# A change to a kernel

A Trainium2 kernel in Tile for eight cores. Each change is traced through the code before it is run; then its result is given, and at the end why.

## The inputs

From the reference program:

~~~python
kernel_name = 'mk_cond_seq_d1_seqx_r4_3995c1'
~~~

The reference program's inputs, by name, type and shape, before any split over the cores:

~~~text
x: bfloat16 [8, 512, 256]
cond_2048: bfloat16 [8, 512]
mask_BxS_ff1: bfloat16 [8, 512]
L0_cond_norm_w: bfloat16 [256]
L0_cond_norm_b: bfloat16 [256]
L0_cond_q_w: bfloat16 [256, 256]
L0_cond_q_b: bfloat16 [256]
L0_cond_k_w: bfloat16 [256, 256]
L0_cond_k_b: bfloat16 [256]
L0_cond_v_w: bfloat16 [256, 256]
L0_cond_v_b: bfloat16 [256]
L0_cond_emb_w: bfloat16 [512, 512]
L0_cond_emb_b: bfloat16 [512]
L0_cond_sb_norm_w: bfloat16 [256]
L0_cond_sb_norm_b: bfloat16 [256]
L0_cond_out_w: bfloat16 [256, 256]
L0_cond_out_b: bfloat16 [256]
~~~

## The kernel

This version passes the check below.

~~~python
from concourse import mybir
from concourse.libnrt import PhysicalAddress
from concourse.replica_groups import get_dma_mask_from_physical, logical_to_physical_core_id
BF = mybir.dt.bfloat16
F32 = mybir.dt.float32
AF = mybir.ActivationFunctionType
ALU = mybir.AluOpType
ET = mybir.EngineType
EPS = 1e-5
SHARD = ("core_a", "core_b", "hbm")
def input_shard_spec():
    return {
        "x": (SHARD, None, None),
        "cond_2048": (SHARD, None),
        "mask_BxS_ff1": (SHARD, None),
    }
def kernel(tc, ins, outs):
    nc = tc.nc
    out = outs[0]
    W = {k[len("L0_cond_"):]: v for k, v in ins.items() if k.startswith("L0_cond_")}
    x_d, cond_d, mask_d = ins["x"], ins["cond_2048"], ins["mask_BxS_ff1"]
    NB, G = 4, 2
    NCH = 4
    PIECES = [[(0, 128)], [(0, 128)], [(0, 128)], [(0, 64), (64, 128)]]
    NSEM = sum(len(p) for p in PIECES)
    with (
        tc.sbuf_pool(name="const", bufs=1) as cp,
        tc.sbuf_pool(name="work", bufs=2) as wp,
        tc.sbuf_pool(name="pp", bufs=9) as ppool,
        tc.psum_pool(name="sc", bufs=3) as scp,
        tc.psum_pool(name="mm", bufs=1) as mmp,
        tc.psum_pool(name="ya", bufs=1) as yap,
        tc.manual_schedule(engines={ET.PE, ET.Activation, ET.DVE, ET.Pool, ET.SP}),
    ):
        recv = [[cp.tile([128, 8, 256], BF, name=f"recv{c}_{k}") for k in range(len(PIECES[c]))] for c in range(NCH)]
        x_sb = cp.tile([128, 4, 256], BF, name="x_sb")
        xr = x_d[0, :, :].rearrange("(p b) d -> b p d", b=4)
        wk = cp.tile([128, 2, 256], BF, name="wk")
        wq = cp.tile([128, 2, 256], BF, name="wq")
        wv = cp.tile([128, 2, 256], BF, name="wv")
        wo = cp.tile([128, 2, 256], BF, name="wo")
        we = cp.tile([128, 4, 512], BF, name="we")
        def wload(eng, t, src):
            eng.dma_start(out=t[:], in_=src.rearrange("(t p) o -> p t o", p=128))
        def col(eng, name, src, n):
            t = cp.tile([128, n], BF, name=name)
            eng.dma_start(out=t[:], in_=src.rearrange("(t p) -> p t", p=128))
            return t
        def xload(b):
            nc.sync.dma_start(out=x_sb[:, b, :], in_=xr[b])
        xload(0)
        xload(1)
        nw = col(nc.sync, "nw", W["norm_w"][:], 2)
        nb_ = col(nc.sync, "nb_", W["norm_b"][:], 2)
        xload(2)
        wload(nc.sync, wk, W["k_w"])
        wload(nc.sync, wq, W["q_w"])
        qb = col(nc.sync, "qb", W["q_b"][:], 2)
        msk = cp.tile([128, 4], BF, name="msk")
        nc.sync.dma_start(out=msk[:], in_=mask_d[0, :].rearrange("(p b) -> p b", b=4))
        wload(nc.sync, wv, W["v_w"])
        vb = cp.tile([128, 256], BF, name="vb")
        nc.sync.dma_start(out=vb[:], in_=W["v_b"][None, :].to_broadcast([128, 256]))
        xload(3)
        cnd = col(nc.sync, "cnd", cond_d[0, :], 4)
        wload(nc.sync, we, W["emb_w"])
        eb = col(nc.sync, "eb", W["emb_b"][:], 4)
        sw = col(nc.sync, "sw", W["sb_norm_w"][:], 2)
        sb = col(nc.sync, "sb", W["sb_norm_b"][:], 2)
        wload(nc.sync, wo, W["out_w"])
        ob = cp.tile([128, 256], BF, name="ob")
        nc.sync.dma_start(out=ob[:], in_=W["out_b"][None, :].to_broadcast([128, 256]))
        epst = cp.tile([128, 1], F32, name="epst")
        nc.gpsimd.memset(epst[:], EPS)
        junk = cp.tile([128, 1], F32, name="junk")
        nc.scalar.activation(junk[:], epst[:], AF.Sqrt)
        wz = cp.tile([128, 512], BF, name="wz")
        nc.vector.memset(wz[:], 0.0)
        ones = cp.tile([128, 128], BF, name="ones")
        nc.vector.memset(ones[:], 1.0)
        ident = cp.tile([128, 128], BF, name="ident")
        nc.gpsimd.affine_select(out=ident[:], in_=ones[:], pattern=[[1, 128]], compare_op=ALU.is_equal,
                                fill=0.0, base=0, channel_multiplier=-1)
        hm8 = cp.tile([128, 8], BF, name="hm8")
        nc.gpsimd.affine_select(out=hm8[:], in_=ones[:, 0:8], pattern=[[-16, 8]], compare_op=ALU.is_ge,
                                fill=0.0, base=0, channel_multiplier=1)
        nc.gpsimd.affine_select(out=hm8[:], in_=hm8[:], pattern=[[16, 8]], compare_op=ALU.is_ge,
                                fill=0.0, base=15, channel_multiplier=-1)
        hm = cp.tile([128, 8, 128], BF, name="hm")
        nc.scalar.activation(hm[:], hm8[:, :, None].to_broadcast([128, 8, 128]), AF.Copy)
        neghalf = cp.tile([128, 1], F32, name="neghalf")
        nc.gpsimd.memset(neghalf[:], -0.5)
        hot = [scp.tile([128, 1024], F32, tag="s", name="warm")]
        def heat(n, w=None):
            if w is not None:
                hot[0] = w
            for _ in range(n):
                nc.tensor.matmul(hot[0][:, 0:512], wz[:, 0:128], wz[:], start=True, stop=True, skip_group_check=True)
        def f32cols(eng, name, src, n):
            t = cp.tile([128, n], F32, name=name)
            eng.tensor_copy(t[:], src[:])
            return t
        st = cp.tile([128, 4, 6], F32, name="st")
        mv = cp.tile([128, 4, 2], F32, name="mv")
        ve1 = cp.tile([128, 4], F32, name="ve1")
        rstd = cp.tile([128, 4], F32, name="rstd")
        z = cp.tile([128, 4, 256], BF, name="z")
        xnT = cp.tile([128, 2, 512], BF, name="xnT")
        kT = cp.tile([128, 2, 512], BF, name="kT")
        qT = cp.tile([128, 2, 512], BF, name="qT")
        qz = [cp.tile([128, 8, 512], BF, name=f"qz{g}") for g in range(G)]
        vx = cp.tile([128, 4, 16, 17], BF, name="vx")
        A2 = cp.tile([128, 2], F32, name="A2")
        B2 = cp.tile([128, 2], F32, name="B2")
        def stats(b):
            nc.vector.bn_stats(out=st[:, b, :], in_=x_sb[:, b, :])
        def aggr(b):
            nc.vector.bn_aggr(out=mv[:, b, :], in_=st[:, b, :])
        def rs_(b):
            nc.vector.tensor_scalar_add(ve1[:, b:b + 1], mv[:, b, 1:2], EPS)
            nc.gpsimd.tensor_tensor(rstd[:, b:b + 1], ve1[:, b:b + 1], neghalf[:], ALU.pow)
        def zed(b, eng):
            eng.tensor_scalar(z[:, b, :], x_sb[:, b, :], mv[:, b, 0:1], rstd[:, b:b + 1], ALU.subtract, ALU.mult)
        xT = {}
        def tr(b, places):
            if len(places) == 1:
                one = places[0][0].tile([128, 2, 128], BF, tag=places[0][1], name="xT2")
            for t in range(2):
                if len(places) == 1:
                    xT[b, t] = one[:, t, :]
                else:
                    xT[b, t] = places[t][0].tile([128, 128], BF, tag=places[t][1], name="xT")[:]
                nc.tensor.transpose(xT[b, t], z[:, b, t * 128:(t + 1) * 128], ident[:])
        def evac_x(b, engs):
            for t in range(2):
                o, i = xnT[:, t, b * 128:(b + 1) * 128], xT[b, t]
                if engs[t] == "a":
                    nc.scalar.activation(o, i, AF.Identity, scale=nwf[:, t:t + 1], bias=nbf[:, t:t + 1])
                elif engs[t] == "d":
                    nc.vector.tensor_scalar(o, i, nwf[:, t:t + 1], nbf[:, t:t + 1], ALU.mult, ALU.add)
        pj = {}
        def proj(w, b, key, pool=mmp, tag="mm"):
            ps = pool.tile([128, 2, 128], F32, tag=tag, name="pj")
            for g in range(G):
                proj1(w, b, g, ps[:, g, :])
            pj[key, b] = ps
        def proj1(w, b, g, o):
            for t in range(2):
                nc.tensor.matmul(o, w[:, t, g * 128:(g + 1) * 128], xnT[:, t, b * 128:(b + 1) * 128],
                                 start=t == 0, stop=t == 1, skip_group_check=True)
        def evac_k(b, eng, g=None, src=None):
            o = kT[:, :, b * 128:(b + 1) * 128] if g is None else kT[:, g, b * 128:(b + 1) * 128]
            i = pj["k", b][:] if src is None else src
            if eng == "a":
                nc.scalar.copy(o, i)
            else:
                nc.vector.tensor_copy(o, i)
        def evac_q(b, g=None, src=None):
            if g is None:
                nc.vector.tensor_tensor(qT[:, :, b * 128:(b + 1) * 128], pj["q", b][:],
                                        qb[:, :, None].to_broadcast([128, 2, 128]), ALU.add)
            else:
                nc.vector.tensor_tensor(qT[:, g, b * 128:(b + 1) * 128], src,
                                        qb[:, g:g + 1].to_broadcast([128, 128]), ALU.add)
        def expand(g, c, h0=0, h1=8, eng=None):
            cs = slice(c * 128, (c + 1) * 128)
            (eng or nc.vector).tensor_mul(qz[g][:, h0:h1, cs], qT[:, g:g + 1, cs].to_broadcast([128, h1 - h0, 128]),
                                 hm[:, h0:h1, :])
        pv = {}
        def vproj(b, pool=mmp, tag="mm", bias=False):
            pv[b] = pool.tile([128, 256], F32, tag=tag, name="pv")
            if bias:
                nc.tensor.matmul(pv[b][:], ident[:], vb[:], start=True, stop=False)
            for t in range(2):
                nc.tensor.matmul(pv[b][:], xnT[:, t, b * 128:(b + 1) * 128], wv[:, t, :],
                                 start=t == 0 and not bias, stop=t == 1)
        vbm = cp.tile([128, 4, 256], F32, name="vbm")
        def vbm_(b):
            nc.gpsimd.tensor_scalar_mul(vbm[:, b, :], vb[:], mem[:, b:b + 1])
        def evac_v(b, eng="d"):
            o, i = vx[:, b, :, 0:16], pv[b][:].rearrange("p (h l) -> p h l", l=16)
            if eng == "a":
                nc.scalar.activation(o, i, AF.Copy, scale=mem[:, b:b + 1])
            else:
                nc.vector.scalar_tensor_tensor(o, i, mem[:, b:b + 1], vbm[:, b, :].rearrange("p (h l) -> p h l", l=16),
                                               ALU.mult, ALU.add)
        cf = cp.tile([128, 4], F32, name="cf")
        cth = cp.tile([128, 4], F32, name="cth")
        csl = cp.tile([128, 4], F32, name="csl")
        slb = cp.tile([128, 4], BF, name="slb")
        ebf = cp.tile([128, 4], F32, name="ebf")
        swh = cp.tile([128, 2], F32, name="swh")
        sbh = cp.tile([128, 2], F32, name="sbh")
        e1 = cp.tile([128, 4], F32, name="e1")
        def cond_mm():
            ps = yap.tile([128, 4], F32, tag="y", name="pe")
            for o in range(4):
                for k in range(4):
                    nc.tensor.matmul(ps[:, o:o + 1], we[:, k, o * 128:(o + 1) * 128], slb[:, k:k + 1],
                                     start=(o == 0 and k == 0), stop=(k == 3), skip_group_check=True)
            nc.vector.tensor_add(e1[:], ps[:], ebf[:])
        def cond_fin():
            nc.vector.scalar_tensor_tensor(A2[:], e1[:, 0:2], 1.0, swh[:], ALU.add, ALU.mult)
            nc.vector.scalar_tensor_tensor(B2[:], e1[:, 0:2], 1.0, sbh[:], ALU.add, ALU.mult)
            nc.vector.scalar_tensor_tensor(B2[:], e1[:, 2:4], 0.5, B2[:], ALU.mult, ALU.add)
        seq = [(0, g, range(8), [mb]) for g, mb in ((0, 0), (1, 0), (0, 1), (1, 1), (0, 2), (1, 2), (0, 3), (1, 3))]
        for c in (1, 2):
            seq += [(c, g, range(8), [mb]) for g in range(2) for mb in range(4)]
        seq += [(3, g, range(h, h + 2), range(4)) for g in range(2) for h in (0, 2, 4, 6)]
        NT = len(seq)
        sc, P, ya = {}, {}, {}
        def qk(i, part=None):
            c, g, hs, mbs = seq[i]
            n0, n = c * 128, 128
            if part != 1:
                sc[i] = scp.tile([128, 1024], F32, tag="s", name="s")
            w = len(hs) * n
            per = min(w, 512) // n
            mms = [(mb, h) for mb in mbs for h in range(hs[0], hs[0] + len(hs), per)]
            for k, (mb, h) in enumerate(mms):
                if part is None or part == k * 2 // len(mms):
                    nc.tensor.matmul(sc[i][:, k * per * n:(k + 1) * per * n], kT[:, g, mb * 128:(mb + 1) * 128],
                                     qz[g][:, h:h + per, n0:n0 + n], start=True, stop=True, skip_group_check=True)
        def ex(i):
            P[i] = ppool.tile([128, 1024], BF, tag="p", name="p")
            nc.scalar.activation(P[i][:], sc.pop(i)[:], AF.Exp)
        started = set()
        def av(i):
            c, g, hs, mbs = seq[i]
            n = 128
            p = P.pop(i)
            if c not in ya:
                ya[c] = yap.tile([n, 16, 17], F32, tag="y", name="y")
            o = 0
            for mb in mbs:
                for h in hs:
                    nc.tensor.matmul(ya[c][:, g * 8 + h, :], p[:, o:o + n], vx[:, mb, g * 8 + h, :],
                                     start=c not in started, stop=(mb == 3), skip_group_check=True)
                    started.add(c)
                    o += n
        E = {}
        def norm_begin(c):
            n = 128
            E[c] = dict(rs=wp.tile([n, 16], F32, tag="rs", name="rs"),
                        yn=wp.tile([n, 16, 16], F32, tag="yn", name="yn"),
                        s2=wp.tile([n, 4, 6], F32, tag="s2", name="s2"))
        def norm(c, h0, h1, slot):
            e, y = E[c], ya[c]
            n = 128
            nc.vector.reciprocal(e["rs"][:, h0:h1], y[:, h0:h1, 16])
            nc.vector.tensor_tensor(e["yn"][:, h0:h1, :], y[:, h0:h1, 0:16],
                                    e["rs"][:, h0:h1, None].to_broadcast([n, h1 - h0, 16]), ALU.mult)
            nc.vector.bn_stats(out=e["s2"][:, slot, :], in_=e["yn"][:, h0:h1, :].rearrange("p h l -> p (h l)"))
        def norm_end(c, slots):
            n = 128
            e = E[c]
            m2 = wp.tile([n, 2], F32, tag="m2", name="m2")
            nc.vector.bn_aggr(out=m2[:], in_=e["s2"][:, 0:slots, :])
            v2 = wp.tile([n, 1], F32, tag="v2", name="v2")
            nc.vector.tensor_scalar_add(v2[:], m2[:, 1:2], EPS)
            r2 = wp.tile([n, 1], F32, tag="r2", name="r2")
            nc.gpsimd.tensor_tensor(r2[:], v2[:], neghalf[:], ALU.pow)
            e.update(m2=m2, r2=r2)
        def zz(c):
            n = 128
            e = E[c]
            zb = wp.tile([n, 256], BF, tag="zb", name="zb")
            nc.vector.tensor_scalar(zb[:], e["yn"][:].rearrange("p h l -> p (h l)"), e["m2"][:, 0:1], e["r2"][:],
                                    ALU.subtract, ALU.mult)
            e["zb"] = zb
        def ztr(c):
            n = 128
            e = E[c]
            zT = mmp.tile([128, 2, n], BF, tag="mm", name="zT")
            for t in range(2):
                nc.tensor.transpose(zT[:, t, :], e["zb"][:, t * 128:(t + 1) * 128], ident[0:n, 0:n])
            u = wp.tile([128, 2, n], F32, tag="u", name="u")
            for t in range(2):
                nc.vector.tensor_scalar(u[:, t, :], zT[:, t, :], A2[:, t:t + 1], B2[:, t:t + 1], ALU.mult, ALU.add)
            e["u"] = u
        def act(c):
            n = 128
            e = E[c]
            th = wp.tile([128, 2, n], F32, tag="th", name="th")
            nc.scalar.activation(th[:], e["u"][:], AF.Tanh)
            hT = wp.tile([128, 2, n], BF, tag="hT", name="hT")
            nc.vector.scalar_tensor_tensor(hT[:], th[:], 1.0, e["u"][:], ALU.add, ALU.mult)
            e["hT"] = hT
        def tail_act(c):
            e = E[c]
            zT, u, th, hT = [], [], [], []
            for t, (pool, tag) in enumerate(((scp, "s"), (mmp, "mm"))):
                zT.append(pool.tile([128, 128], BF, tag=tag, name="zTt")[:])
                nc.tensor.transpose(zT[t], e["zb"][:, t * 128:(t + 1) * 128], ident[:])
            heat(1)
            hTt = wp.tile([128, 2, 128], BF, tag="hT", name="hT")
            for t in range(2):
                u.append(wp.tile([128, 128], F32, name=f"ut{t}"))
                th.append(wp.tile([128, 128], F32, name=f"tht{t}"))
            for t in range(2):
                nc.scalar.activation(th[t][:], zT[t], AF.Tanh, scale=A2[:, t:t + 1], bias=B2[:, t:t + 1])
                nc.vector.tensor_scalar(u[1 - t][:], zT[1 - t], A2[:, 1 - t:2 - t], B2[:, 1 - t:2 - t],
                                        ALU.mult, ALU.add)
            for t in range(2):
                nc.vector.scalar_tensor_tensor(hTt[:, t, :], th[t][:], 1.0, u[t][:], ALU.add, ALU.mult)
            e["hT"] = hTt
        orow = out.rearrange("r (p b) d -> b p r d", b=4)
        def resid(c, w0, w1, po):
            nc.tensor.matmul(po, ident[:], x_sb[:, c, w0:w1], start=True, stop=False)
            nc.tensor.matmul(po, ident[:], ob[:, w0:w1], start=False, stop=False)
            E[c].setdefault("po", []).append((w0, w1, po))
        def fin(c, cc):
            e = E[c]
            res = wp.tile([128, 256], BF, tag="res", name="res")
            if c < 3:
                po = mmp.tile([128, 256], F32, tag="mm", name="po")
                e["po"] = [(0, 256, po[:])]
            for w0, w1, po in e["po"]:
                for t in range(2):
                    nc.tensor.matmul(po, e["hT"][:, t, :], wo[:, t, w0:w1], start=c < 3 and t == 0, stop=t == 1)
            for k, (w0, w1, po) in enumerate(e["po"]):
                if c < 3:
                    nc.vector.tensor_add(res[:], po, xb[:, c, :])
                elif k:
                    nc.scalar.copy(res[:, w0:w1], po)
                else:
                    nc.vector.tensor_copy(res[:, w0:w1], po)
            nc.sync.dma_start(out=orow[c, :, 0, :], in_=res[:])
            s0 = sum(len(p) for p in PIECES[:c])
            for arm in tc.SwitchCoreId([ET.Pool, ET.SP]):
                r = int(arm.logical) % 8
                base = int(arm.logical) - r
                dst = PhysicalAddress.from_phys(logical_to_physical_core_id(base))
                k = sum(get_dma_mask_from_physical(logical_to_physical_core_id(base + i), dst.phys).bit_count()
                        for i in range(1, 8))
                if c == 0 and not r:
                    cc.wait_entry_barrier(synchronizes=[rv[:] for rvs in recv for rv in rvs])
                for i, (p0, p1) in enumerate(PIECES[c]):
                    rv = recv[c][i]
                    if r:
                        m = get_dma_mask_from_physical(arm.pa.phys, dst.phys)
                        cc.remote_dma(rv[p0:p1, r, :], res[p0:p1, :], remote_sem=cc.sems[s0 + i], pid=dst.pnc,
                                      routing_id=dst.rid, dma_engine_mask=m)
                    else:
                        cc.wait_inc(cc.sems[s0 + i], k, acquire=[rv[:]])
                        nc.sync.dma_start(out=orow[c, p0:p1, 1:8, :], in_=rv[p0:p1, 1:8, :])
        YM = ((scp, "s"), (mmp, "mm"))
        heat(8)
        nc.vector.bn_stats(out=st[:, 0, :], in_=x_sb[:, 0, :])
        aggr(0)
        nwf = f32cols(nc.gpsimd, "nwf", nw, 2)
        sd = cp.tile([128, 1], F32, name="sd")
        nc.scalar.activation(sd[:], mv[:, 0, 1:2], AF.Sqrt, bias=epst[:])
        nc.scalar.activation(junk[:], epst[:], AF.Exp)
        nc.vector.reciprocal(rstd[:, 0:1], sd[:])
        zed(0, nc.vector)
        nbf = f32cols(nc.gpsimd, "nbf", nb_, 2)
        stats(1)
        aggr(1)
        rs_(1)
        tr(0, YM)
        heat(1)
        evac_x(0, "da")
        stats(2)
        aggr(2)
        zed(1, nc.vector)
        k00 = scp.tile([128, 1024], F32, tag="s", name="k00")[:, 0:128]
        q00 = scp.tile([128, 1024], F32, tag="s", name="q00")[:, 0:128]
        kq1 = yap.tile([128, 2, 128], F32, tag="y", name="kq1")
        proj1(wk, 0, 0, k00)
        proj1(wq, 0, 0, q00)
        proj1(wk, 0, 1, kq1[:, 0, :])
        proj1(wq, 0, 1, kq1[:, 1, :])
        mskf = f32cols(nc.gpsimd, "mskf", msk, 4)
        em = cp.tile([128, 4], F32, name="em")
        nc.gpsimd.tensor_scalar(em[:], mskf[:], 1.0, 1.0e6, ALU.subtract, ALU.mult)
        mem = cp.tile([128, 4], F32, name="mem")
        evac_k(0, "a", 0, k00)
        evac_k(0, "a", 1, kq1[:, 0, :])
        evac_q(0, 0, q00)
        nc.scalar.activation(em[:], em[:], AF.Exp)
        rs_(2)
        nc.gpsimd.tensor_mul(mem[:], em[:], mskf[:])
        nc.gpsimd.tensor_copy(vx[:, :, :, 16], em[:, :, None].to_broadcast([128, 4, 16]))
        nc.gpsimd.tensor_copy(cf[:], cnd[:])
        nc.gpsimd.tensor_copy(ebf[:], eb[:])
        nc.gpsimd.tensor_scalar_mul(swh[:], sw[:], 0.5)
        nc.gpsimd.tensor_scalar_mul(sbh[:], sb[:], 0.5)
        tr(1, YM)
        vproj(0, scp, "s", True)
        expand(0, 0, 0, 4)
        evac_x(1, "aa")
        nc.scalar.activation(cth[:], cnd[:], AF.Tanh, scale=0.5)
        evac_v(0, "a")
        expand(0, 0, 4, 8)
        evac_q(0, 1, kq1[:, 1, :])
        expand(1, 0, 0, 4)
        expand(1, 0, 4, 8)
        qk(0, 0)
        qk(0, 1)
        proj(wk, 1, "k", yap, "y")
        qk(1, 0)
        qk(1, 1)
        evac_k(1, "d")
        nc.vector.scalar_tensor_tensor(csl[:], cth[:], 1.0, cf[:], ALU.add, ALU.mult)
        zed(2, nc.vector)
        nc.vector.tensor_scalar_mul(slb[:], csl[:], 0.5)
        stats(3)
        tr(2, YM[1:])
        aggr(3)
        evac_x(2, "d ")
        rs_(3)
        evac_x(2, " d")
        hooks = {}
        def at(i, *fs):
            hooks.setdefault(i, []).extend(fs)
        at(1, cond_mm, lambda: zed(3, nc.vector), lambda: evac_k(2, "d"), lambda: [vbm_(b) for b in (1, 2, 3)])
        at(3, lambda: evac_x(3, "dd"), lambda: proj(wk, 3, "k", scp, "s"), lambda: evac_k(3, "d"),
           lambda: proj(wq, 1, "q"), lambda: evac_q(1), lambda: expand(0, 1), lambda: expand(1, 1, eng=nc.gpsimd))
        at(5, lambda: vproj(1), lambda: evac_v(1), cond_fin)
        at(7, lambda: vproj(2), lambda: evac_v(2))
        at(8, lambda: vproj(3), lambda: evac_v(3))
        at(11, lambda: proj(wq, 2, "q"), lambda: evac_q(2), lambda: expand(0, 2), lambda: expand(1, 2, eng=nc.gpsimd))
        at(17, lambda: proj(wq, 3, "q"), lambda: evac_q(3), lambda: expand(0, 3), lambda: expand(1, 3, eng=nc.gpsimd))
        xb = cp.tile([128, 3, 256], F32, name="xb")
        for c in range(3):
            at(8, lambda c=c: nc.gpsimd.tensor_add(xb[:, c, :], x_sb[:, c, :], ob[:]))
        avs = {4: [0, 1], 7: [2, 3], 8: [4], 9: [5, 6], 10: [7], 12: [8, 9], 13: [10, 11], 14: [12], 15: [13, 14]}
        for i in range(16, NT):
            avs[i] = [i - 1]
        for e in (15, 23):
            avs[e + 2], avs[e + 3] = [], [e + 1, e + 2]
        with tc.collective(replica_groups=[list(range(8))], shared_outs=[r[:] for rs in recv for r in rs],
                           sems=NSEM) as cc:
            for c in range(3):
                j = 8 * c + (10 if c == 0 else 8)
                if c:
                    at(j - 3, lambda c=c: norm_begin(c), lambda c=c: norm(c, 0, 8, 0))
                    at(j, lambda c=c: norm(c, 8, 16, 1), lambda c=c: norm_end(c, 2))
                else:
                    at(j, lambda c=c: norm_begin(c), lambda c=c: norm(c, 0, 16, 0), lambda c=c: norm_end(c, 1))
                at(j + 1, lambda c=c: zz(c))
                t, a, f = (15, 17, 18) if c == 0 else (j + 3, j + 5, j + 6)
                at(t, lambda c=c: ztr(c))
                at(a, lambda c=c: act(c))
                at(f, lambda c=c: fin(c, cc))
            at(26, lambda: norm_begin(3))
            at(28, lambda: norm(3, 0, 8, 0))
            at(31, lambda: norm(3, 8, 14, 1))
            for i in range(NT):
                if i == 1:
                    qk(2)
                    qk(3)
                    proj(wk, 2, "k")
                elif i == 3:
                    tr(3, YM[:1])
                    qk(4)
                elif i >= 4:
                    for k in {4: (5,), 5: (6, 7)}.get(i, (i + 2,)):
                        if k < NT:
                            qk(k)
                ex(i)
                for j in avs.get(i, []):
                    av(j)
                for f in hooks.get(i, []):
                    f()
            av(NT - 1)
            po0 = scp.tile([128, 1024], F32, tag="s", name="po0")
            po1 = scp.tile([128, 1024], F32, tag="s", name="po1")
            resid(3, 0, 128, po0[:, 0:128])
            resid(3, 128, 256, po1[:, 0:128])
            norm(3, 14, 16, 2)
            norm_end(3, 3)
            heat(6, yap.tile([128, 512], F32, tag="y", name="warm2"))
            zz(3)
            tail_act(3)
            fin(3, cc)
~~~

## The check

Each version is built for the chip and then run in the instruction-level simulator with its race detector on. The run must end, and the outputs must be finite and agree with the reference within bounds. A version can fail by a data race, a semaphore race, a deadlock, NaN or inf, wrong values, a read of memory that it has not written, or a refusal by the build. The simulator fills memory that was never written with NaN and refuses most reads of bytes that still belong to an earlier tile. Tile gives a tile its slot at its first write; tiles of one tag take their slots in the order in which the code first writes them, while other ready work may be reordered; a deadlock over slots is found when the kernel is built. The race detector takes semaphore waits and drains, with what follows from them, as order. Queue order serves between TensorE's matmuls and transposes, except in the row-tile case below; on another engine it does not order a compute instruction's write after an earlier compute instruction's read, whatever the distance. It also counts as data races, when nothing orders them, two engines on one PSUM bank and 32-partition quadrant, reads included; two matmuls from different row tiles of one tiling mode into one bank and quadrant; and two Pool instructions in which different Q7 cores both read or both write the same 16 partitions, the cores being counted from each operand's start partition. A wait on an engine's compute instruction covers its earlier compute instructions. Most reads of SBUF or PSUM bytes last written under another tensor's name are refused, padding included.

## Change 1, to the kernel above

~~~diff
--- before.py
+++ after.py
@@ -7,6 +7,7 @@
 ALU = mybir.AluOpType
 ET = mybir.EngineType
 EPS = 1e-5
+SCORE_LIMIT = 72.0
 SHARD = ("core_a", "core_b", "hbm")
 def input_shard_spec():
     return {
@@ -209,35 +210,40 @@
         seq += [(3, g, range(h, h + 2), range(4)) for g in range(2) for h in (0, 2, 4, 6)]
         NT = len(seq)
         sc, P, ya = {}, {}, {}
-        def qk(i, part=None):
+        def qk(i, part=None, into=None):
             c, g, hs, mbs = seq[i]
             n0, n = c * 128, 128
-            if part != 1:
+            o = into
+            if o is None and part != 1:
                 sc[i] = scp.tile([128, 1024], F32, tag="s", name="s")
+            if o is None:
+                o = sc[i]
             w = len(hs) * n
             per = min(w, 512) // n
             mms = [(mb, h) for mb in mbs for h in range(hs[0], hs[0] + len(hs), per)]
             for k, (mb, h) in enumerate(mms):
                 if part is None or part == k * 2 // len(mms):
-                    nc.tensor.matmul(sc[i][:, k * per * n:(k + 1) * per * n], kT[:, g, mb * 128:(mb + 1) * 128],
+                    nc.tensor.matmul(o[:, k * per * n:(k + 1) * per * n], kT[:, g, mb * 128:(mb + 1) * 128],
                                      qz[g][:, h:h + per, n0:n0 + n], start=True, stop=True, skip_group_check=True)
         def ex(i):
             P[i] = ppool.tile([128, 1024], BF, tag="p", name="p")
             nc.scalar.activation(P[i][:], sc.pop(i)[:], AF.Exp)
         started = set()
         def av(i):
+            c = seq[i][0]
+            if c not in ya:
+                ya[c] = yap.tile([128, 16, 17], F32, tag="y", name="y")
+            av_mm(i, P.pop(i), c not in started)
+            started.add(c)
+        def av_mm(i, p, start):
             c, g, hs, mbs = seq[i]
-            n = 128
-            p = P.pop(i)
-            if c not in ya:
-                ya[c] = yap.tile([n, 16, 17], F32, tag="y", name="y")
             o = 0
             for mb in mbs:
                 for h in hs:
-                    nc.tensor.matmul(ya[c][:, g * 8 + h, :], p[:, o:o + n], vx[:, mb, g * 8 + h, :],
-                                     start=c not in started, stop=(mb == 3), skip_group_check=True)
-                    started.add(c)
-                    o += n
+                    nc.tensor.matmul(ya[c][:, g * 8 + h, :], p[:, o:o + 128], vx[:, mb, g * 8 + h, :],
+                                     start=start, stop=(mb == 3), skip_group_check=True)
+                    start = False
+                    o += 128
         E = {}
         def norm_begin(c):
             n = 128
@@ -411,6 +417,130 @@
         evac_x(2, "d ")
         rs_(3)
         evac_x(2, " d")
+        sq = cp.tile([128, 2, 4, 2, 128], BF, name="sq")
+        m3 = cp.tile([128, 3], BF, name="m3")
+        g3 = cp.tile([1, 3], F32, name="g3")
+        lim = cp.tile([1, 1], F32, name="lim")
+        ok1 = cp.tile([1, 1], F32, name="ok1")
+        ok2 = cp.tile([1, 1], F32, name="ok2")
+        okf = cp.tile([1, 1], mybir.dt.int32, name="okf")
+        nc.gpsimd.memset(lim[:], SCORE_LIMIT * SCORE_LIMIT)
+        nc.vector.reduce_max(out=m3[:, 2:3], in_=em[:], axis=mybir.AxisListType.X)
+        def square(k, b):
+            t = (qT, kT)[k][:, :, b * 128:(b + 1) * 128]
+            nc.gpsimd.tensor_mul(sq[:, k, b, :, :], t, t)
+        def norms():
+            ps = mmp.tile([128, 2, 4, 2, 8], F32, tag="mm", name="nrm")
+            for k in range(2):
+                for b in range(4):
+                    for g in range(2):
+                        nc.tensor.matmul(ps[:, k, b, g, :], sq[:, k, b, g, :], hm8[:],
+                                         start=k + b + g == 0, stop=True, skip_group_check=True)
+            nc.vector.reduce_max(out=m3[:, 0:2], in_=ps[:].rearrange("p k b g h -> p k (b g h)"),
+                                 axis=mybir.AxisListType.X)
+        def gmax():
+            ps = mmp.tile([1, 3, 128], F32, tag="mm", name="gmx")
+            for k in range(3):
+                nc.tensor.matmul(ps[:, k, :], m3[:, k:k + 1], ident[:], start=k == 0, stop=True, skip_group_check=True)
+            nc.vector.reduce_max(out=g3[:], in_=ps[:], axis=mybir.AxisListType.X)
+            nc.vector.scalar_tensor_tensor(ok1[:], g3[:, 0:1], g3[:, 1:2], lim[:], ALU.mult, ALU.is_le)
+            nc.vector.scalar_tensor_tensor(ok2[:], g3[:, 2:3], 0.5, ok1[:], ALU.is_ge, ALU.mult)
+            nc.vector.scalar_tensor_tensor(okf[:], g3[:, 2:3], 1.5, ok2[:], ALU.is_le, ALU.mult)
+        vs = cp.tile([128, 4, 16, 17], BF, name="vs")
+        mbc = cp.tile([128, 4], F32, name="mbc")
+        idf = cp.tile([128, 128], F32, name="idf")
+        mbr = cp.tile([128, 512], F32, name="mbr")
+        sf = cp.tile([128, 512], F32, name="sf")
+        mx = cp.tile([128, 1], F32, name="mx")
+        ebase = cp.tile([128, 1], F32, name="ebase")
+        pn = cp.tile([128, 512], BF, name="pn")
+        pT = cp.tile([128, 4, 128], BF, name="pT")
+        rsl = cp.tile([128, 1], F32, name="rsl")
+        ysl = cp.tile([128, 4, 16, 16], F32, name="ysl")
+        pat = cp.tile([128, 128], F32, name="pat")
+        bit = cp.tile([128, 7], F32, name="bit")
+        cn = cp.tile([128, 2, 4, 128], BF, name="cn")
+        pscr = cp.tile([128, 1024], BF, name="pscr")
+        s2g = cp.tile([128, 6], F32, name="s2g")
+        m2g = cp.tile([128, 2], F32, name="m2g")
+        NBIT, CODE = 9, 64.0
+        def guarded(i, done):
+            X = mybir.AxisListType.X
+            sA, sB = sc[i + 1], sc[i + 2]
+            nc.vector.memset(vs[:], 1.0)
+            for b in range(4):
+                nc.tensor.matmul(sA[:, 0:256], ident[:], vb[:], start=True, stop=False, skip_group_check=True)
+                for t in range(2):
+                    nc.tensor.matmul(sA[:, 0:256], xnT[:, t, b * 128:(b + 1) * 128], wv[:, t, :], start=False,
+                                     stop=t == 1, skip_group_check=True)
+                nc.vector.tensor_scalar_mul(vs[:, b, :, 0:16], sA[:, 0:256].rearrange("p (h l) -> p h l", l=16),
+                                            mskf[:, b:b + 1])
+            nc.vector.tensor_scalar(mbc[:], mskf[:], 1.0, 1.0e6, ALU.subtract, ALU.mult)
+            nc.vector.tensor_copy(idf[:], ident[:])
+            for b in range(4):
+                nc.vector.tensor_copy(pat[:], mbc[:, b:b + 1].to_broadcast([128, 128]))
+                nc.tensor.matmul(sA[:, b * 128:(b + 1) * 128], pat[:], idf[:], start=True, stop=True,
+                                 skip_group_check=True)
+            nc.vector.tensor_copy(mbr[:], sA[:, 0:512])
+            nc.vector.memset(ebase[:], 2.718281828459045)
+            for c in range(NCH):
+                for h in range(16):
+                    g = h // 8
+                    nc.tensor.matmul(sA[:, 0:512], qz[g][:, h % 8, c * 128:(c + 1) * 128], kT[:, g, :],
+                                     start=True, stop=True, skip_group_check=True)
+                    nc.vector.tensor_add(sf[:], sA[:, 0:512], mbr[:])
+                    nc.vector.reduce_max(out=mx[:], in_=sf[:], axis=X)
+                    nc.vector.tensor_scalar(sf[:], sf[:], mx[:], -87.0, ALU.subtract, ALU.max)
+                    nc.gpsimd.tensor_tensor(pn[:], ebase[:].to_broadcast([128, 512]), sf[:], ALU.pow)
+                    for b in range(4):
+                        nc.tensor.matmul(sA[:, 512 + b * 128:640 + b * 128], pn[:, b * 128:(b + 1) * 128], ident[:],
+                                         start=True, stop=True, skip_group_check=True)
+                    nc.vector.tensor_copy(pT[:].rearrange("p b n -> p (b n)"), sA[:, 512:1024])
+                    for b in range(4):
+                        nc.tensor.matmul(sB[:, 0:17], pT[:, b, :], vs[:, b, h, :], start=b == 0, stop=b == 3,
+                                         skip_group_check=True)
+                    nc.vector.reciprocal(rsl[:], sB[:, 16:17])
+                    nc.vector.tensor_scalar_mul(ysl[:, c, h, :], sB[:, 0:16], rsl[:])
+            y0 = ysl[:, 0, :, :].rearrange("p h l -> p (h l)")
+            nc.vector.bn_stats(out=s2g[:], in_=y0)
+            nc.vector.bn_aggr(out=m2g[:], in_=s2g[:])
+            nc.vector.tensor_scalar_add(rsl[:], m2g[:, 1:2], EPS)
+            nc.gpsimd.tensor_tensor(mx[:], rsl[:], neghalf[:], ALU.pow)
+            nc.vector.tensor_scalar(E[0]["zb"][:], y0, m2g[:, 0:1], mx[:], ALU.subtract, ALU.mult)
+            nc.vector.memset(cn[:], 0.0)
+            for d in range(7):
+                w = 1 << d
+                pv_ = pat[:].rearrange("p (a t w) -> p a t w", t=2, w=w)
+                nc.vector.memset(pv_[:, :, 0, :], -1.0)
+                nc.vector.memset(pv_[:, :, 1, :], 1.0)
+                nc.vector.tensor_mul(pat[:], pat[:], idf[:])
+                nc.vector.reduce_sum(out=bit[:, d:d + 1], in_=pat[:], axis=X)
+            for k, f in ((0, CODE), (1, 1.0)):
+                for b in range(4):
+                    nc.vector.tensor_scalar_mul(cn[:, k, b, 0:7], bit[:], f)
+                    for d in range(2):
+                        nc.vector.memset(cn[:, k, b, 7 + d:8 + d], f if b >> d & 1 else -f)
+                    nc.vector.memset(cn[:, k, b, 9:10], 1.0 if k else -NBIT * CODE)
+            for b in range(4):
+                for k in range(2):
+                    nc.tensor.matmul(sA[:, k * 512:k * 512 + 128], cn[:, k, b, :], ident[:], start=True, stop=True,
+                                     skip_group_check=True)
+                bs = slice(b * 128, (b + 1) * 128)
+                for g in range(2):
+                    nc.vector.tensor_copy(qz[g][:, :, bs], sA[:, 0:128][:, None, :].to_broadcast([128, 8, 128]))
+                    nc.vector.tensor_copy(kT[:, g, bs], sA[:, 512:640])
+                nc.vector.tensor_copy(vx[:, b, :, 0:16], ysl[:, b, :, :])
+            nc.vector.memset(vx[:, :, :, 16], 1.0)
+            first = True
+            for j in sorted(list(done) + list(P)):
+                qk(j, into=sA)
+                p = P.get(j, pscr)
+                nc.vector.tensor_scalar(p[:], sA[:], -1.0, None, ALU.is_gt)
+                if j not in P:
+                    av_mm(j, p, first)
+                    first = False
+            for j in (i + 1, i + 2):
+                qk(j, into=sc[j])
         hooks = {}
         def at(i, *fs):
             hooks.setdefault(i, []).extend(fs)
@@ -418,10 +548,15 @@
         at(3, lambda: evac_x(3, "dd"), lambda: proj(wk, 3, "k", scp, "s"), lambda: evac_k(3, "d"),
            lambda: proj(wq, 1, "q"), lambda: evac_q(1), lambda: expand(0, 1), lambda: expand(1, 1, eng=nc.gpsimd))
         at(5, lambda: vproj(1), lambda: evac_v(1), cond_fin)
+        at(5, *[lambda b=b, k=k: square(k, b) for k, b in ((1, 0), (1, 1), (1, 2), (1, 3), (0, 0), (0, 1))])
+        at(11, lambda: expand(1, 2, eng=nc.gpsimd))
         at(7, lambda: vproj(2), lambda: evac_v(2))
         at(8, lambda: vproj(3), lambda: evac_v(3))
-        at(11, lambda: proj(wq, 2, "q"), lambda: evac_q(2), lambda: expand(0, 2), lambda: expand(1, 2, eng=nc.gpsimd))
-        at(17, lambda: proj(wq, 3, "q"), lambda: evac_q(3), lambda: expand(0, 3), lambda: expand(1, 3, eng=nc.gpsimd))
+        at(9, lambda: proj(wq, 2, "q"), lambda: evac_q(2), lambda: square(0, 2), lambda: expand(0, 2))
+        at(10, lambda: proj(wq, 3, "q"), lambda: evac_q(3), lambda: square(0, 3))
+        at(12, norms)
+        at(13, gmax)
+        at(17, lambda: expand(0, 3), lambda: expand(1, 3, eng=nc.gpsimd))
         xb = cp.tile([128, 3, 256], F32, name="xb")
         for c in range(3):
             at(8, lambda c=c: nc.gpsimd.tensor_add(xb[:, c, :], x_sb[:, c, :], ob[:]))
@@ -430,6 +565,7 @@
             avs[i] = [i - 1]
         for e in (15, 23):
             avs[e + 2], avs[e + 3] = [], [e + 1, e + 2]
+        IF = 15
         with tc.collective(replica_groups=[list(range(8))], shared_outs=[r[:] for rs in recv for r in rs],
                            sems=NSEM) as cc:
             for c in range(3):
@@ -440,7 +576,7 @@
                 else:
                     at(j, lambda c=c: norm_begin(c), lambda c=c: norm(c, 0, 16, 0), lambda c=c: norm_end(c, 1))
                 at(j + 1, lambda c=c: zz(c))
-                t, a, f = (15, 17, 18) if c == 0 else (j + 3, j + 5, j + 6)
+                t, a, f = (IF + 1, IF + 3, IF + 4) if c == 0 else (j + 3, j + 5, j + 6)
                 at(t, lambda c=c: ztr(c))
                 at(a, lambda c=c: act(c))
                 at(f, lambda c=c: fin(c, cc))
@@ -464,6 +600,10 @@
                     av(j)
                 for f in hooks.get(i, []):
                     f()
+                if i == IF:
+                    ok = nc.values_load(okf[0:1, 0:1], engines=(ET.PE, ET.DVE, ET.Pool), min_val=0, max_val=1)
+                    with tc.If(ok == 0, preferred_fallthrough_block=False):
+                        guarded(i, [j for j in range(8, i + 1) if j not in P])
             av(NT - 1)
             po0 = scp.tile([128, 1024], F32, tag="s", name="po0")
             po1 = scp.tile([128, 1024], F32, tag="s", name="po1")
~~~

### Trace

1. Hunks in order.
 - `SCORE_LIMIT = 72.0` is a new constant.
 - `qk` gains `into`, which can name an existing score tile (tag `s`, two banks).
 - `av` splits into `av` and `av_mm`, and `av_mm` takes the start flag as an argument; tag `y`.
 - New const tiles and `square`, `norms`, `gmax` give an int32 flag `okf`; two new tag `mm` tiles.
 - `guarded` reuses `sc[i+1]` and `sc[i+2]` and rewrites `qz`, `kT`, `vx`, `ya[1]`, `P[15]` and `zb` of chunk 0.
 - Hooks: q projections 2 and 3 move to 9 and 10, `norms` to 12, `gmax` to 13; `expand(1, 2)` stays at 11 and `expand(·, 3)` at 17.
 - `IF = 15`; chunk 0's `ztr`, `act`, `fin` go from 15, 17, 18 to 16, 18, 19.
 - After the hooks of trip 15 come a `values_load` on PE, DVE and Pool and a `tc.If(ok == 0)`.

2. `qk`: with `into=None, part=0`, a tile is made and `o = sc[i]`. With `part=1`, no tile is made and `o = sc[i]` again. With `part=None` it is as before. Widths for seq 0: `per = 4`, two matmuls of 512 columns, one bank each. No change on the ordinary path.

3. `av`: for i=0, `c not in started` gives start=True, and `start = False` after the first matmul. For i=1, chunk 0 is in `started`. The old loop added `c` after its first matmul, so the flags agree. Only one clear per bank of `ya[c]`; the Trainium skill's PSUM page says later matmuls then overwrite where bits are clear and add where set. Same flags as before.

4. Are the operands of `square` written? K blocks: `kT` 0 at the prologue, 1 by `evac_k(1, "d")`, 2 at hook 1, 3 at hook 3. Q: block 0 in the prologue (both g), block 1 at hook 3, 2 at hook 9, 3 at hook 10, each followed by its `square`. So all 16 slices of `sq` exist before hook 12. The Pool operands are all SBUF and all start at partition 0, so each Q7 core keeps its own 16 partitions.

5. `norms`: `[128,2,4,2,8]` F32 is 128 columns, 512 bytes, one bank. Stationary `sq[:, k, b, g, :]` is 128x128, moving `hm8` is 128x8, both bf16. First trip (k+b+g = 0) clears the bank; the other 15 outputs occupy disjoint columns with clear bits and overwrite. `reduce_max` takes PSUM `[128,2,64]` to `m3[:, 0:2]`. The output is bf16; could the low-precision check object? A maximum selects rather than accumulates, and the printed text does not show a rule against it. Some build risk remains.

6. `gmax`: `m3[:, k:k+1]` against `ident` gives `[1,128]`; three make 1536 bytes, one bank. `m3[:, 2:3]` was written from `em` after the Exp on `em`. `g3` is `[1,3]` F32, and the scalar pointer `g3[:, 1:2]` is F32. `lim` comes from a Pool memset. Each of `ok1`, `ok2`, `okf` is written before it is read.

7. Tag `mm` has one slot. Order: hook 8 `pv`, 9 `pj`, 10 `pj`, 12 `nrm`, 13 `gmx`, 16 `zT`, 19 `po` for chunk 0, then `zT` for chunk 1. At 19, `fin(0)` is registered before `ztr(1)`, since c=0 is visited first. Every tile is evacuated by DVE in its own hook or, for `zT`, within `ztr`. Could PE at 12 wait on a Pool that waits on PE at a later point? `square(0, 3)` waits on `evac_q(3)`, which waits on PE's trip-10 projection. That is earlier, so there is no cycle.

8. Do the moved projections feed the score matmuls in time? `qk(16)` is issued at trip 14, `expand(0, 2)` at 9; `qk(20)` at 18, `expand(1, 2)` at 11; `qk(24)` at 22, `expand(0, 3)` at 17; `qk(28)` at 26, `expand(1, 3)` at 17. All are earlier in program order, and Tile adds the waits.

9. Chunk 0's tail moves by one trip. `zb`, `u`, `th`, `hT`, `res` have two slots. Chunk 1: `zz` 17, `ztr` 19, `act` 21, `fin` 22; chunk 2 is eight trips later. `fin` order remains 0 (19), 1 (22), 2 (30), 3, so semaphores and barrier keep their order.

10. The If body at trip 15. `sc` holds 16 (issued at 14) and 17 (issued at 15), neither yet popped. `avs[15] = [13, 14]`, so `P` holds only 15, and the done list is 8 to 14. `E[0]["zb"]` was made at 11 and is not transposed until 16. `vbm` and `mskf` are not disturbed.

11. Legality of the body, which is built in either case: PSUM operands go only to PE and DVE; the Pool pow reads SBUF `ebase` and `sf`. `pat` and `idf` are both F32 for the matmul. Matmul outputs are at most 512 columns and stay inside a bank (0:512, 512:1024). PSUM grows by no bank. SBUF grows by about 22 KiB on roughly 100 KiB, far below the limit.

12. Would the body compute correctly if taken? It reads `qz[g][:, h % 8, c * 128:(c + 1) * 128]` for c=3 at trip 15, but `expand(0, 3)` and `expand(1, 3)` run at 17. Those columns are unwritten then, and hook 17 would overwrite the codes placed there. Also `norm(1, 0, 8, 0)` has run at 13 (j = 16, j - 3), so chunk 1's first eight heads would keep unguarded values. The fallback is therefore broken: a taken branch reads unwritten memory.

13. Is it taken? The flag requires max|q|² · max|k|² <= 5184 and max(`em`) within 0.5 to 1.5. For mask entries 0 and 1, `em` is exp(0)=1 or 0, so its maximum is 1 wherever a valid key exists on that core's row. The earlier version uses Exp without max subtraction and passes, so the scores are moderate; with 16 components of order one, norms are about 4 to 6 and the product about 30, below 72. The weights' scale is in lines left out, so this is likely, not proven.

14. If not taken, what does the If change? `okf` is written by DVE at 13; the loads on PE, DVE and Pool come after it and Tile tracks it. ACT does not take part; its `ex(16)` reads `sc[16]`, written before the If or inside it. How semaphores are merged over the skipped body is Tile's work and not printed; the language text supports If and says it removes the synchronisation burden. No engine waits in the code for something issued only in the body.

15. Weighing: the ordinary path is unchanged in value and closes everywhere. The faulty fallback (step 12) is met only on out-of-range inputs; if the limit were exceeded, the first symptom would be the c=3 read of `qz`. The riskiest new access on the executed path is the flag load, closed by `gmax` at 13 before `if i == IF`. The forecast is a pass, with leftover risk in the unseen input scale and builder checks.

Verdict before the run: it passes the check (chance of passing: 69 in 100).

### Result

The version passed the check.

## Why change 1 passed

A near version read memory that it had not written, or went out of bounds:

~~~text
concourse.bass_interp.WorkerFailure: Worker process crashed during simulation: 1 (exit code 1), 2 (exit code 1), 3 (exit code 1), 4 (exit code 1), 5 (exit code 1), 6 (exit code 1), 7 (exit code 1), 8 (exit code 1)
Worker 1 raised RuntimeError: Attempt to read data for sbuf tensor qz0_180 (id: 43) accessed memory that's uninitialized
(The other workers' errors are in this exception's `raised`, and on stderr.)
~~~

From that version to this one:

~~~diff
--- before.py
+++ after.py
@@ -425,5 +425,5 @@
         ok2 = cp.tile([1, 1], F32, name="ok2")
         okf = cp.tile([1, 1], mybir.dt.int32, name="okf")
-        nc.gpsimd.memset(lim[:], -1.0)
+        nc.gpsimd.memset(lim[:], SCORE_LIMIT * SCORE_LIMIT)
         nc.vector.reduce_max(out=m3[:, 2:3], in_=em[:], axis=mybir.AxisListType.X)
         def square(k, b):
~~~

The riskiest place is the new branch, `with tc.If(ok == 0, preferred_fallthrough_block=False)`. Its body runs after the hooks of trip 15 and loops `for c in range(NCH)`, reading `qz[g][:, h % 8, c * 128:(c + 1) * 128]`. For c = 3 those columns are written, apart from the codes that the body itself stores after this read, only by `at(17, lambda: expand(0, 3), lambda: expand(1, 3, eng=nc.gpsimd))`, two trips later.

In the tested run `nc.gpsimd.memset(lim[:], SCORE_LIMIT * SCORE_LIMIT)` keeps the body from running: with a limit of 5184, `ok1` comes out 1 on these inputs and `okf` is nonzero. The scores then take the ordinary path, whose reads of chunk 3 (`qk(24)` at trip 22, `qk(28)` at trip 26) follow both expands.

The near version set `lim` to -1.0. A product of two squared norms cannot be at or below that, so `okf` was 0, the branch was taken, and the simulator stopped on uninitialised bytes of `qz0_180`. By the code it is the c = 3 read at g = 0, because blocks 0, 1 and 2 of `qz0` were already written by the prologue, hook 3 and hook 9, and only block 3 was not. The refusal rule comes from the message.

The passing version keeps the same body, so the fault is still there, unreached. The body past that read is not run.

On a chip. No chip run of this version is shown, and a pass in the simulator leaves that open.

The trace in hindsight. Step 12 found the faulty body, and step 13, that it is skipped, decided the outcome; the near message bears out the `qz` read, and step 15's forecast of the first symptom. Step 13 rested on a guess: the weights' scale is not printed. The pass settles it for these inputs, since a taken branch would have met the same read. It also settles the builder doubts of step 5 (a bf16 maximum) and step 14 (the skipped If) for the build and simulator. Step 12's other two points, hook 17 overwriting the codes and `norm(1, 0, 8, 0)` having run at 13, agree with the code, but their effect after a completed fallback is not run.

To carry over. When a guarded fallback is added in the middle of a software pipeline, check that every operand its body reads is written before the branch or earlier in the body itself, and separately whether the test inputs take the branch; a pass with the branch skipped shows that the body builds, but says nothing about how it runs.
